# A change to a kernel

A Trainium2 kernel in raw Bass. Each change is traced through the code before it is run; then its result is given, and at the end why.

## The reference

~~~python
import numpy as np
import jax
import jax.numpy as jnp
def _softmax(x, axis=-1):
    return jax.nn.softmax(x, axis=axis)
def _gelu(x):
    return jax.nn.gelu(x, approximate=True)
def _silu(x):
    return jax.nn.silu(x)
def _sigmoid(x):
    return jax.nn.sigmoid(x)
def _layernorm(x, axis=-1, eps=1e-05):
    m = jnp.mean(x, axis=axis, keepdims=True)
    v = jnp.var(x, axis=axis, keepdims=True)
    return (x - m) / jnp.sqrt(v + eps)
def _scatter_add(tgt, idx, src, axis=0):
    return tgt.at[idx].add(src)
def _segment_sum(src, seg, n):
    return jax.ops.segment_sum(src, seg, n)
kernel_name = 'mk_xattn_ffn_d1_seqx_r8_2c07eb'
def setup_inputs(seed: int=0):
    np.random.seed(seed)
    _w = jnp.asarray
    def _rec_inputs():
        import jax
        import jax.numpy as jnp
        _rk = jax.random.key(seed)
        x = 7.22e-05 + 1 * jax.random.normal(jax.random.fold_in(_rk, 1), (16, 56, 256), jnp.float32)
        _lenS = 56 - jax.random.randint(jax.random.fold_in(_rk, 7), (16,), 0, max(1, 56 // 4) + 1, jnp.int32)
        _lenS2 = 1500 - jax.random.randint(jax.random.fold_in(_rk, 8), (16,), 0, max(1, 1500 // 4) + 1, jnp.int32)
        _ctx_512P = jax.random.normal(jax.random.fold_in(_rk, 11), (16, 16, 64), jnp.float32)
        _ctx_512c = jax.random.dirichlet(jax.random.fold_in(_rk, 511), 0.3 * jnp.ones((16,), jnp.float32), (16, 1500))
        _ctx_512t = jnp.einsum('bsk,bkd->bsd', _ctx_512c, _ctx_512P)
        _ctx_512t = _ctx_512t * jax.lax.rsqrt(jnp.mean(jnp.square(_ctx_512t)) + 1e-12) * 0.953939
        ctx_512 = -0.000514642 + 1.00011 * (_ctx_512t + 0.3 * jax.random.normal(jax.random.fold_in(_rk, 611), (16, 1500, 64), jnp.float32))
        return (x, ctx_512)
    x, ctx_512 = _rec_inputs()
    def _L0_xattn_setup():
        import jax, jax.numpy as jnp
        import numpy as np
        B, S, H, NH, L = (2, 256, 256, 16, 64)
        HD = H // NH
        key = jax.random.key(seed)
        k1, k2, k3, k4, k5 = jax.random.split(key, 5)
        scale = 0.02
        return {'q': jax.random.normal(k1, (B, S, H), dtype=jnp.float32), 'latent_kv': jax.random.normal(k2, (B, S, L), dtype=jnp.float32), 'Wq': jax.random.normal(k3, (H, H), dtype=jnp.float32) * scale, 'Wkv_expand': jax.random.normal(k4, (2 * H, L), dtype=jnp.float32) * scale, 'Wout': jax.random.normal(k5, (H, H), dtype=jnp.float32) * scale}
    _L0_xattn_all = _L0_xattn_setup()
    _L0_xattn_in = {k: v for k, v in _L0_xattn_all.items() if k in ('Wq', 'Wkv_expand', 'Wout')}
    del _L0_xattn_all
    def _L0_ffn_setup():
        import jax, jax.numpy as jnp
        import numpy as np
        EPS = 1e-05
        def _quant_weight(w):
            scale = jnp.mean(jnp.abs(w)) + EPS
            wq = jnp.clip(jnp.round(w / scale), -1.0, 1.0)
            return (wq, scale)
        def _quant_act(x):
            s = jnp.max(jnp.abs(x), axis=-1, keepdims=True) / 127.0 + EPS
            xq = jnp.clip(jnp.round(x / s), -128.0, 127.0)
            return (xq, s)
        def _qlinear(x, w):
            wq, ws = _quant_weight(w)
            xq, xs = _quant_act(x)
            y = jnp.einsum('bsi,oi->bso', xq, wq)
            return y * xs * ws
        key = jax.random.key(seed)
        k1, k2, k3, k4 = jax.random.split(key, 4)
        H, I = (256, 1024)
        x = jax.random.normal(k1, (4, 512, H), dtype=jnp.float32)
        w_gate = jax.random.normal(k2, (I, H), dtype=jnp.float32) * (1.0 / np.sqrt(H))
        w_up = jax.random.normal(k3, (I, H), dtype=jnp.float32) * (1.0 / np.sqrt(H))
        w_down = jax.random.normal(k4, (H, I), dtype=jnp.float32) * (1.0 / np.sqrt(I))
        return {'x': x, 'w_gate': w_gate, 'w_up': w_up, 'w_down': w_down}
    _L0_ffn_all = _L0_ffn_setup()
    _L0_ffn_in = {k: v for k, v in _L0_ffn_all.items() if k in ('w_gate', 'w_up', 'w_down')}
    del _L0_ffn_all
    return {'x': x, 'ctx_512': ctx_512, 'L0_xattn_Wq': _L0_xattn_in['Wq'], 'L0_xattn_Wkv_expand': _L0_xattn_in['Wkv_expand'], 'L0_xattn_Wout': _L0_xattn_in['Wout'], 'L0_ffn_w_gate': _L0_ffn_in['w_gate'], 'L0_ffn_w_up': _L0_ffn_in['w_up'], 'L0_ffn_w_down': _L0_ffn_in['w_down']}
def reference(x, ctx_512, L0_xattn_Wq, L0_xattn_Wkv_expand, L0_xattn_Wout, L0_ffn_w_gate, L0_ffn_w_up, L0_ffn_w_down):
    import jax
    import jax.numpy as jnp
    def _L0_xattn_ref(q, latent_kv, Wq, Wkv_expand, Wout):
        import jax, jax.numpy as jnp
        import numpy as np
        B, S, H, NH, L = (2, 256, 256, 16, 64)
        HD = H // NH
        b, sq, _ = q.shape
        sk = latent_kv.shape[1]
        qp = q @ Wq.T
        kv = latent_kv @ Wkv_expand.T
        k, v = jnp.split(kv, 2, axis=-1)
        qh = qp.reshape(b, sq, NH, HD).transpose(0, 2, 1, 3)
        kh = k.reshape(b, sk, NH, HD).transpose(0, 2, 1, 3)
        vh = v.reshape(b, sk, NH, HD).transpose(0, 2, 1, 3)
        inv_sqrt_d = 1.0 / jnp.sqrt(jnp.float32(HD))
        scores = jnp.einsum('bhqd,bhkd->bhqk', qh, kh) * inv_sqrt_d
        causal = jnp.tril(jnp.ones((sq, sk), dtype=bool))
        scores = jnp.where(causal, scores, jnp.finfo(scores.dtype).min)
        attn = jax.nn.softmax(scores, axis=-1)
        out = jnp.einsum('bhqk,bhkd->bhqd', attn, vh)
        out = out.transpose(0, 2, 1, 3).reshape(b, sq, H)
        return out @ Wout.T
    def _L0_ffn_ref(x, w_gate, w_up, w_down):
        import jax, jax.numpy as jnp
        import numpy as np
        EPS = 1e-05
        def _quant_weight(w):
            scale = jnp.mean(jnp.abs(w)) + EPS
            wq = jnp.clip(jnp.round(w / scale), -1.0, 1.0)
            return (wq, scale)
        def _quant_act(x):
            s = jnp.max(jnp.abs(x), axis=-1, keepdims=True) / 127.0 + EPS
            xq = jnp.clip(jnp.round(x / s), -128.0, 127.0)
            return (xq, s)
        def _qlinear(x, w):
            wq, ws = _quant_weight(w)
            xq, xs = _quant_act(x)
            y = jnp.einsum('bsi,oi->bso', xq, wq)
            return y * xs * ws
        gate = jax.nn.silu(_qlinear(x, w_gate))
        up = _qlinear(x, w_up)
        return _qlinear(gate * up, w_down)
    x = x + _L0_xattn_ref(_layernorm(x, axis=-1), ctx_512, L0_xattn_Wq, L0_xattn_Wkv_expand, L0_xattn_Wout)
    x = x + _L0_ffn_ref(_layernorm(x, axis=-1), L0_ffn_w_gate, L0_ffn_w_up, L0_ffn_w_down)
    return x
_drawn_inputs = setup_inputs
def setup_inputs(seed=0):
    import zlib
    import numpy as np
    out = dict(_drawn_inputs(seed))
    spreads = {}
    factors = {'L0_xattn_Wq': 62.609}
    for name, (base, spread) in spreads.items():
        noise = np.random.default_rng([zlib.crc32(name.encode()), seed]).standard_normal(out[name].shape)
        drawn = base * np.exp(spread * noise) if base else spread * noise
        out[name] = jnp.asarray(drawn.astype(out[name].dtype))
    for name, factor in factors.items():
        out[name] = (out[name] * factor).astype(out[name].dtype)
    return out
~~~

## The kernel

This version passes the check below. Parts that the changes do not touch are left out, as marked.

~~~python
from contextlib import ExitStack
from concourse import mybir
F32, BF16, F16 = mybir.dt.float32, mybir.dt.bfloat16, mybir.dt.float16
ALU = mybir.AluOpType
ACT = mybir.ActivationFunctionType
AX_X = mybir.AxisListType.X
P = 128
EPS = 1e-5
NEG = -3.0e38
MAGIC = 1.5 * 2.0 ** 23
CODED = MAGIC + 0x4600
NT_SLOT0 = 8
GU0 = NT_SLOT0
# ... lines 14 to 41 stand in the diff
           ('gpsimd', 'gpsimd'), ('vector', 'vector')]
FINISHER = ['gpsimd', 'gpsimd', 'gpsimd', 'gpsimd', 'gpsimd', 'vector', 'vector']
def xattn_ffn(nc, x, ctx_512, wq, wkv, wout, w_gate, w_up, w_down, out):
    B, S, C = x.shape
    L = ctx_512.shape[2]
    I = w_gate.shape[0]
    HD = 16
    R = 3
    NB = 4
    NH = C // HD
    T = B * S
    NT = T // P
    HALVES = C // P
    NP = B // 2
# ... lines 56 to 61 stand in the diff
    NC8 = I // P
    GC = 512
    NG = I // GC
    HC = GC // P
    WN = I * C
    WF = WN // P
    PIECE = 1024
    NPIECE = WF // PIECE
    SCALE = float(HD) ** -0.5
# ... lines 71 to 80 stand in the diff
    for t in range(NT):
# ... lines 82 to 93 stand in the diff
    with ExitStack() as ctx:
        def sb(name, shape, dt=F32):
            return ctx.enter_context(nc.sbuf_tensor(name, shape, dt))
        def sem(name):
            return ctx.enter_context(nc.semaphore(name))
# ... lines 99 to 104 stand in the diff
        xn_sb = sb("xn_sb", [P, 4, C])
        xnT = sb("xnT", [P, HALVES, T])
        wqT = sb("wqT", [P, HALVES, C])
        woT = sb("woT", [P, HALVES, C])
        wkvT = sb("wkvT", [P, 2 * C])
        ctxT = sb("ctxT", [P, KT + Q - S])
# ... lines 111 to 120 stand in the diff
        ident_h = sb("ident_h", [P, P], F16)
# ... lines 122 to 128 stand in the diff
        table_in, table_out = sb("table_in", [P, 1]), sb("table_out", [P, 1])
        mean_w = sb("mean_w", [P, P])
# ... lines 131 to 146 left out
        warm = tern[:, 0, 0:512]
# ... lines 148 to 151 left out
        o_sb = sb("o_sb", [P, NT, C])
        g_sb = wf_sb[:, 0, :].rearrange("p (n i) -> p n i", n=2)
        h_int = wf_sb[:, 1, :].rearrange("p (n c i) -> p n c i", n=2, c=NG)
        SC = ctx.enter_context(nc.psum_tensor("sc", [P, 4, 512], F32))
# ... lines 156 to 162 stand in the diff
        const_ready = sem("const_ready")
        pads_ready = sem("pads_ready")
        max_ready, stats_ready = sem("max_ready"), sem("stats_ready")
        y_amax_ready, y_scale_ready = sem("y_amax_ready"), sem("y_scale_ready")
        h_amax_ready, h_scale_ready = sem("h_amax_ready"), sem("h_scale_ready")
# ... lines 168 to 174 stand in the diff
        exp_ready, rden_ready = sem("exp_ready"), sem("rden_ready")
        veps_ready, negm_ready, rstd_ready = sem("veps_ready"), sem("negm_ready"), sem("rstd_ready")
        y_ready = sem("y_ready")
        yint_ready = sem("yint_ready")
        asum_ready = sem("asum_ready")
        w_inv_ready = sem("w_inv_ready")
        w_int_ready, tern_ready = sem("w_int_ready"), sem("tern_ready")
        gu_written, silu_ready, h_ready = sem("gu_written"), sem("silu_ready"), sem("h_ready")
        gu_scale_ready = sem("gu_scale_ready")
        table_in_ready = sem("table_in_ready")
        warm_ready = sem("warm_ready")
        o_ready = sem("o_ready")
        r_ready = sem("r_ready")
# ... lines 188 to 191 left out
        def wait_read(eng, *jobs):
            for bank in range(NB):
                counts = [misc_no[j] // NB + 1 for j in jobs if misc_no[j] % NB == bank]
                if counts:
                    eng.wait_ge(misc_read[bank], max(counts))
# ... lines 197 to 202 left out
        CONSTS = ["ident", "minus_half", "head_mask", "sel", "causal", "ident_h"]
        def const(eng, name):
            eng.wait_ge(const_ready, CONSTS.index(name) + 1)
# ... lines 206 to 218 stand in the diff
            if ROUNDER[t][c] != engine:
                return
            eng.wait_ge(r_ready, t + 1)
            if t >= 2:
                eng.wait_ge(misc_written, misc_no[("ht", t - 2)] + 1)
            ops.tensor_scalar(h_int[:, t % 2, c, :], h_sb[:, t % 3, GC * c:GC * c + GC], r_tok[:, 1, t:t + 1], CODED,
                              ALU.mult, ALU.add).then_inc(hint_ready[engine, c], 1)
        block = ctx.enter_context(nc.Block())
        def load(eng, name):
            kind, i = name[:-1], int(name[-1])
            if kind == "x":
                a, b = X_PARTS[i]
                eng.dma_start(x_sb[:, a:b, :], x_v[:, a:b, :]).then_inc(x_in[i], 16)
            elif kind == "ctx":
# ... lines 233 to 241 stand in the diff
                eng.dma_start(wo_sb[:, :, :], wout.rearrange("(o p) c -> p o c", p=P)).then_inc(wo_in, 16)
            else:
                w = (w_gate, w_up, w_down)[i]
                eng.dma_start(wf_sb[:, i, :].rearrange("p (a c) -> p a c", c=w.shape[1]),
                              w.rearrange("(a p) c -> p a c", p=P)).then_inc(wf_in[i], 16)
        def read_misc(eng, copy, job):
            n = misc_no[job]
            kind, i = job[0], job[1]
            bank = MI[n % NB]
            eng.wait_ge(misc_written, n + 1)
            if kind == "wkvT":
                last = copy(wkvT[:, :], bank[:, :])
            elif kind == "ctxT":
                last = copy(ctxT[:, 0:KT], bank[:, 0:KT])
            elif kind == "k":
                last = copy(kT[:, i, job[2], :], bank[:, 0:KT])
            elif kind in ("wqT", "woT"):
                last = copy((wqT if kind == "wqT" else woT)[:, :, :],
                            bank[:, :].rearrange("p (i o) -> p i o", i=HALVES))
            elif kind == "xT":
                last = copy(xnT[:, :, P * i:P * i + P], bank[:, 0:C].rearrange("p (i o) -> p i o", i=HALVES))
            elif kind == "q":
                last = copy(qT[:, :, 4 * i:4 * i + 4, 0:S],
                            bank[:, 0:2 * CT].rearrange("p (i b q) -> p i b q", i=HALVES, q=S), scale=SCALE)
# ... lines 266 to 272 stand in the diff
                last = copy(w_scale[:, i:i + 1], bank[:, 0:1], bias=EPS)
# ... lines 274 to 280 stand in the diff
            elif kind == "ht":
                if i >= 2:
                    eng.wait_ge(misc_written, misc_no[("dn", i - 2)] + 1)
                last = copy(hT[:, i % 2, :, :], bank[:, :].bitcast(F16).rearrange("p (c q) -> p c q", c=NC8),
                            scale=256.0, bias=-1536.0)
            last.then_inc(misc_read[n % NB], 1)
# ... lines 287 to 304 left out
        def _(pool):
# ... lines 306 to 367 left out
            def widen_k(s):
                widen(pool, nc.gpsimd, s, "gpsimd")
# ... lines 370 to 375 left out
            def second_layer_norm(s):
                if s in OP_AT:
                    t = OP_AT[s]
                    if t >= 2:
                        pool.wait_ge(y_amax_ready, t - 1)
# ... lines 381 to 388 stand in the diff
                    nc.gpsimd.tensor_scalar(y_int[:, t % 2, :], y_sb[:, t % 2, :], r_tok[:, 0, t:t + 1], CODED,
                                            ALU.mult, ALU.add).then_inc(yint_ready, 1)
            def round_weights(s):
                for i in range(3 * NPIECE):
                    if s == ROUND_SLOTS[i]:
# ... lines 394 to 402 left out
            def add_residual(s):
                t = s - DN0
                if 0 <= t < NT and FINISHER[t] != "vector":
                    wait_read(pool, ("dn", t))
# ... lines 407 to 426 stand in the diff
            def load_tables(function):
                nc.scalar.activation(table_out[:, :], table_in[:, :], function)
            for name in ACT_LOADS:
                if name == "tables":
# ... lines 431 to 434 left out
            def copy(dst, src, scale=1.0, bias=0.0):
                return nc.scalar.activation(dst, src, ACT.Copy, scale=scale, bias=bias)
            read_misc_jobs(act, copy, "scalar", -1)
            def exponentials(s):
                u = s
                if 0 <= u < NP:
                    act.wait_ge(sub_ready, u + 1)
                    nc.scalar.activation(probs[:, u % R, :, 0:S], probs[:, u % R, :, 0:S],
                                         ACT.Exp).then_inc(exp_ready, 1)
            def load_silu_tables(s):
                if s == NP - 1:
# ... lines 446 to 451 stand in the diff
                    read_misc(act, copy, ("tr", u, 0))
                    read_misc(act, copy, ("tr", u, 1))
            def sum_magnitudes(s):
                if s in ABS_SLOTS:
                    w = ABS_SLOTS.index(s)
# ... lines 457 to 480 left out
            def scale_down_product(s):
                t = s - DN0
                if 0 <= t < NT and FINISHER[t] != "vector":
                    n = misc_no[("dn", t)]
                    act.wait_ge(misc_written, n + 1)
                    act.wait_ge(dn_scale_ready, t + 1)
# ... lines 487 to 499 stand in the diff
                silu_gate(s, 1)
                read_gated(s)
                scale_down_product(s)
        @block.vector
        def _(dve):
            def copy(dst, src, scale=None, bias=None):
                if bias is not None:
                    return nc.vector.tensor_scalar(dst, src, 1.0, bias, ALU.mult, ALU.add)
                if scale is not None:
                    return nc.vector.tensor_scalar(dst, src, scale, 1.0, ALU.mult, ALU.mult)
                return nc.vector.tensor_copy(dst, src)
            nc.vector.memset(table_in[:, :], 0.0).then_inc(table_in_ready, 1)
# ... lines 512 to 522 stand in the diff
                    dve.wait_ge(x_in[x_part(t)], 16)
                    nc.vector.bn_stats(stats[:, t, :], x_sb[:, t, :]).then_inc(stats_ready, 1)
                for t in range(first, last):
                    dve.wait_ge(stats_ready, t + 1)
                    nc.vector.bn_aggr(mv[:, t, :], stats[:, t, :]).then_inc(mv_ready, 1)
            def scores_of(u):
# ... lines 529 to 534 stand in the diff
            for job in misc[-1]:
                if reader(job) == "vector" and job != ("ctxT", 0):
                    read_misc(dve, copy, job)
            widen(dve, nc.vector, -1, "vector")
            def read_misc_banks(s):
                read_misc_jobs(dve, copy, "vector", s)
            def score_maxima(s):
                u = s
                if u < NP:
                    dve.wait_ge(scores_written, u + 1)
                    nc.vector.tensor_reduce(mx[:, u % R, :].rearrange("p (r h) -> p r h", r=2), scores_of(u), axis=AX_X,
                                            op=ALU.max).then_inc(max_ready, 1)
            def subtract_maxima(s):
                u = s
                if u < NP:
                    dve.wait_ge(max_ready, u + 1)
                    if u >= R:
                        dve.wait_ge(misc_written, misc_no[("tr", u - R, 1)] + 1)
                    nc.vector.tensor_tensor(probs[:, u % R, :, 0:S].rearrange("p (r h) k -> p r h k", r=2),
                                            scores_of(u),
                                            mx[:, u % R, :].rearrange("p (r h) -> p r h", r=2)[:, :, :, None]
# ... lines 556 to 570 stand in the diff
                    if s == at:
                        ln1_moments(4 + i, 5 + i)
            def widen_k(s):
                widen(dve, nc.vector, s, "vector")
            def add_attention(s):
                if s in OP_AT:
                    t = OP_AT[s]
                    n = misc_no[("op", t)]
                    dve.wait_ge(misc_written, n + 1)
                    nc.vector.tensor_tensor(x_sb[:, t, :], MI[n % NB][:, 0:C], x_sb[:, t, :],
                                            ALU.add).then_inc(misc_read[n % NB], 1)
# ... lines 582 to 586 left out
            def second_moments(s):
                if s in OP_AT:
                    t = OP_AT[s]
# ... lines 590 to 614 stand in the diff
                                            ALU.mult).then_inc(gu_scale_ready, 1)
            def invert_weight_scale(s):
                for w in range(3):
                    if s == MEAN_SLOTS[w]:
                        wait_read(dve, ("mean", w))
                        nc.vector.reciprocal(w_inv[:, w:w + 1], w_scale[:, w:w + 1]).then_inc(w_inv_ready, 1)
# ... lines 621 to 655 left out
            def add_down_product(s):
                t = s - DN0
                if 0 <= t < NT:
                    if FINISHER[t] != "vector":
                        return
                    n = misc_no[("dn", t)]
                    dve.wait_ge(misc_written, n + 1)
                    dve.wait_ge(dn_scale_ready, t + 1)
# ... lines 664 to 684 stand in the diff
                second_stats(s)
                gate_up_scales(s)
# ... lines 687 to 693 stand in the diff
                gated_scales(s)
# ... lines 695 to 699 left out
        def _(pe):
            def mm(*a, **k):
                return nc.tensor.matmul(*a, **k)
            def take_bank(job):
                n = misc_no[job]
                if n >= NB:
                    pe.wait_ge(misc_read[n % NB], n // NB)
                return MI[n % NB]
            def write_values(i):
# ... lines 709 to 714 left out
                for b in range(VB):
                    c0 = S * (VB * i + b)
                    for half in range(2):
                        rows = slice(Q * half, Q * half + Q)
                        for par in range(2):
                            last = mm(both[half][Q * par:Q * par + Q, P * b:P * b + P], ctxT[rows, c0:c0 + Q],
                                      wv[rows, par, :, :], start=True, stop=True)
                            if b == VB - 1 and par == 1:
                                last.then_inc(misc_written, 1)
            def write_misc(job):
                kind, i = job[0], job[1]
                if kind == "v":
                    if i < 2:
                        write_values(i)
                    return
# ... lines 730 to 741 stand in the diff
                elif kind == "k":
                    hf = job[2]
                    rows = slice(Q * i, Q * i + Q)
                    wait_read(pe, ("wkvT", 0), ("ctxT", 0))
                    last = mm(bank[:, 0:KT], wkvT[rows, P * hf:P * hf + P], ctxT[rows, 0:KT], start=True, stop=True)
                elif kind in ("wqT", "woT"):
                    pe.wait_ge(wq_in if kind == "wqT" else wo_in, 16)
# ... lines 749 to 776 left out
                last.then_inc(misc_written, 1)
            def scores(s):
# ... lines 779 to 785 left out
                if u == 0:
                    const(pe, "causal")
# ... lines 788 to 794 stand in the diff
                        out_ = SC[Q * par:Q * par + Q, b + r, 0:2 * CT].rearrange("p (h k) -> p h k", k=S)
                        mm(out_, sel[rows, :], causal[rows, None, :].to_broadcast([Q, 2 * RH, S]), start=True, stop=False)
                for hf in range(HALVES):
                    for r in range(2):
                        rows = slice(Q * r, Q * r + Q)
                        for par in range(2):
                            c0 = S * (2 * j + par)
                            out_ = SC[Q * par:Q * par + Q, b + r, CT * hf:CT * hf + CT]
                            last = mm(out_.rearrange("p (h k) -> p h k", k=S), qT[rows, hf, 2 * u + par, :],
                                      k_wide[rows, c, hf, :, c0:c0 + S], start=False, stop=(hf == HALVES - 1))
                last.then_inc(scores_written, 1)
            def transpose_probabilities(s):
                u = s - 1
                if 0 <= u < NP:
                    pe.wait_ge(exp_ready, u + 1)
                    for r in range(2):
                        bank = take_bank(("tr", u, r))
                        for m in range(4):
                            h0 = 2 * RH * r + 2 * m
                            last = nc.tensor.transpose(bank[:, P * m:P * m + P],
                                                       probs[:, u % R, h0:h0 + 2, :].rearrange("p h k -> p (h k)"),
                                                       ident[:, :])
                        last.then_inc(misc_written, 1)
            def products_with_v(s):
                u = s - 1
# ... lines 820 to 842 stand in the diff
                if 0 <= t < NT:
                    for w in range(2):
                        j = 4 * t + 2 * c + w
                        if j == 0:
                            pe.wait_ge(sub_ready, NP)
# ... lines 848 to 853 left out
                        for a in range(HALVES):
# ... lines 855 to 865 stand in the diff
            def output_projection(s):
                if s in OP_AT:
# ... lines 868 to 874 stand in the diff
                    last.then_inc(misc_written, 1)
            def transpose_gated(s):
                t = s - HT0
                if 0 <= t < NT:
# ... lines 879 to 886 left out
                    last.then_inc(misc_written, 1)
            def down_projection(s):
                t = s - DN0
                if 0 <= t < NT:
                    bank = take_bank(("dn", t))
# ... lines 892 to 894 left out
                    for c in range(NC8):
                        last = mm(bank[:, 0:C], hT[:, t % 2, c, :], wdT[:, :, c, :],
                                  start=(c == 0), stop=(c == NC8 - 1))
# ... lines 898 to 911 stand in the diff
                transpose_gated(s)
                down_projection(s)
_INS = ["x", "ctx_512", "L0_xattn_Wq", "L0_xattn_Wkv_expand", "L0_xattn_Wout",
# ... lines 915 to 933 left out
~~~

## The check

Each version is built for the chip and then run in the instruction-level simulator with its race detector on. The run must end, and the outputs must be finite and agree with the reference within bounds. A version can fail by a data race, a semaphore race, a deadlock, NaN or inf, wrong values, a read of memory that it has not written, or a refusal by the build. The simulator fills memory that was never written with NaN and refuses most reads of bytes that still belong to an earlier tile. The race detector takes semaphore waits and drains, with what follows from them, as order. Queue order serves between TensorE's matmuls and transposes, except in the row-tile case below; on another engine it does not order a compute instruction's write after an earlier compute instruction's read, whatever the distance. It also counts as data races, when nothing orders them, two engines on one PSUM bank and 32-partition quadrant, reads included; two matmuls from different row tiles of one tiling mode into one bank and quadrant; and two Pool instructions in which different Q7 cores both read or both write the same 16 partitions, the cores being counted from each operand's start partition. A wait on an engine's compute instruction covers its earlier compute instructions. Most reads of SBUF or PSUM bytes last written under another tensor's name are refused, padding included.

## Change 1, to the kernel above

~~~diff
--- before.py
+++ after.py
@@ -14,28 +14,29 @@
 HT0 = GU0 + 2
 DN0 = HT0 + 1
 OP_SLOTS = [3, 4, 5, 6, 7, 8, 9]
-Y_SLOTS = [4, 5, 6, 7, 8, 9, 10]
+AMAX_SLOTS = [4, 5, 6, 7, 8, 9, 10]
 XQ_SLOTS = [5, 6, 7, 8, 9, 10, 11]
 LN1_SLOTS = [0, 0, 1]
-ABS_SLOTS = [1, 2, 3]
-MEAN_SLOTS = [2, 3, 4]
-ROUND_SLOTS = [3, 3, 4, 4, 5, 5]
-SIGN_SLOTS = [3, 4, 4, 5, 6, 6]
-WARM_PRODUCTS = 7
+ABS_SLOTS = [0, 1, 2]
+MEAN_SLOTS = [1, 2, 3]
+ROUND_SLOTS = [2, 2, 3, 4, 4, 5]
+SIGN_SLOTS = [3, 3, 4, 5, 5, 6]
+WARM_PRODUCTS = 9
+WARM_MORE = {('wkvT', 0): 3, ('ctxT', 0): 2}
 X_PARTS = [(0, 2), (2, 4), (4, 7)]
-SYNC_LOADS = ['x0', 'ctx0', 'ctx2', 'x1', 'wq0', 'x2', 'f0', 'f1', 'wo0', 'f2']
-ACT_LOADS = ['wkv0', 'wkv1', 'ctx1', 'ctx3', 'tables']
-MISC_JOBS = {-1: [('wkvT', 0), ('ctxT', 0), ('k', 0, 0), ('k', 0, 1), ('wqT', 0), ('xT', 0), ('xT', 1), ('q', 0),
-                  ('xT', 2), ('xT', 3)],
-             0: [('v', 0), ('v', 2), ('q', 1)],
-             1: [('k', 1, 0), ('k', 1, 1), ('xT', 4)],
-             2: [('v', 1), ('v', 3), ('woT', 0)],
-             3: [('xT', 5), ('q', 2)],
-             4: [('xT', 6)],
-             5: [('q', 3)]}
-VECTOR_READS = [('ctxT', 0), ('xT', 1), ('xT', 4), ('woT', 0)]
+SYNC_LOADS = ['x0', 'ctx0', 'ctx1', 'x1', 'x2', 'f0', 'wo0', 'f1', 'f2']
+ACT_LOADS = ['wkv0', 'wq0', 'ctx2', 'ctx3', 'tables']
+MISC_JOBS = {-1: [('wkvT', 0), ('ctxT', 0), ('wqT', 0), ('k', 0, 0), ('k', 0, 1), ('xT', 0), ('xT', 1), ('q', 0)],
+             0: [('v', 0), ('v', 2), ('xT', 2), ('xT', 3), ('q', 1)],
+             1: [('k', 1, 0), ('k', 1, 1), ('xT', 4), ('xT', 5), ('woT', 0)],
+             2: [('v', 1), ('v', 3), ('q', 2)],
+             3: [('xT', 6)],
+             4: [('q', 3)]}
+VECTOR_READS = [('ctxT', 0), ('xT', 1), ('k', 0, 1), ('woT', 0)]
+KEY_GROUPS = [[(0, 1), (1, 2), (2, 4)], [(0, 2), (2, 4)]]
 WIDENINGS = {(-1, 'vector'): [(0, 0, 0), (0, 1, 0)],
-             (0, 'gpsimd'): [(0, 0, 1), (0, 1, 1)],
+             (-1, 'gpsimd'): [(0, 0, 1), (0, 1, 1)],
+             (0, 'gpsimd'): [(0, 0, 2), (0, 1, 2)],
              (2, 'gpsimd'): [(1, 0, 0), (1, 1, 0)],
              (3, 'gpsimd'): [(1, 0, 1), (1, 1, 1)]}
 ROUNDER = [('gpsimd', 'gpsimd'), ('gpsimd', 'gpsimd'), ('gpsimd', 'gpsimd'), ('gpsimd', 'gpsimd'), ('gpsimd', 'gpsimd'),
@@ -56,6 +57,7 @@
     PJ = NP // 2
     Q = 64
     RH = Q // HD
+    HV = HD + 1
     CT = 2 * 2 * S
     KT = PJ * 2 * S
     VB = 4
@@ -71,10 +73,10 @@
     assert T % P == 0 and S <= Q and HALVES == 2 and NG == 2 and KT <= 512 and NT == 7 and L == Q and NP == GU0
     SLOTS = DN0 + NT
     OP_AT = {s: t for t, s in enumerate(OP_SLOTS)}
-    Y_AT = {s: t for t, s in enumerate(Y_SLOTS)}
-    for slots in (OP_SLOTS, Y_SLOTS, LN1_SLOTS, ABS_SLOTS, MEAN_SLOTS, ROUND_SLOTS, SIGN_SLOTS):
+    AMAX_AT = {s: t for t, s in enumerate(AMAX_SLOTS)}
+    for slots in (OP_SLOTS, AMAX_SLOTS, LN1_SLOTS, ABS_SLOTS, MEAN_SLOTS, ROUND_SLOTS, SIGN_SLOTS):
         assert slots == sorted(slots)
-    assert len(OP_AT) == len(Y_AT) == NT and LN1_SLOTS[-1] < OP_SLOTS[0]
+    assert len(OP_AT) == len(AMAX_AT) == NT and LN1_SLOTS[-1] < OP_SLOTS[0]
     misc = {s: list(MISC_JOBS.get(s, [])) for s in range(-1, SLOTS)}
     for w in range(3):
         misc[MEAN_SLOTS[w]] += [("mean", w)]
@@ -82,12 +84,13 @@
         misc[XQ_SLOTS[t]] += [("xqT", t)]
     misc_no = {job: n for n, job in enumerate(misc[-1])}
     for s in range(SLOTS):
+        at_jobs = [("aT", s - 2)] if 0 <= s - 2 < NP else []
         tr_jobs = [("tr", s - 1, 0), ("tr", s - 1, 1)] if 0 <= s - 1 < NP else []
         op_jobs = [("op", OP_AT[s])] if s in OP_AT else []
         pv_jobs = [("pv", s - 1)] if 0 <= s - 1 < NP else []
         ht_jobs = [("ht", s - HT0)] if 0 <= s - HT0 < NT else []
         dn_jobs = [("dn", s - DN0)] if 0 <= s - DN0 < NT else []
-        for job in tr_jobs + op_jobs + misc[s] + pv_jobs + ht_jobs + dn_jobs:
+        for job in at_jobs + tr_jobs + misc[s] + op_jobs + pv_jobs + ht_jobs + dn_jobs:
             misc_no[job] = len(misc_no)
     def reader(job):
         return "vector" if job in VECTOR_READS else "scalar"
@@ -99,6 +102,7 @@
         x_sb = sb("x_sb", [P, NT, C])
         ctx_sb = sb("ctx_sb", [2 * S, PJ, 2, L])
         wq_sb = sb("wq_sb", [P, HALVES, C])
+        wkv_in_sb = sb("wkv_in_sb", [P, 4, L])
         wkv_sb = sb("wkv_sb", [P, 4, 2, L])
         wo_sb = sb("wo_sb", [P, HALVES, C])
         wf_sb = sb("wf_sb", [P, 3, WF])
@@ -111,10 +115,11 @@
         kT = sb("kT", [P, 2, HALVES, KT])
         k_wide = sb("k_wide", [P, 2, HALVES, RH, KT])
         qT = sb("qT", [P, HALVES, B, Q])
-        v_wide = sb("v_wide", [P, B, NH // 2, 2 * HD])
+        v_wide = sb("v_wide", [P, B, NH // 2, 2 * HV])
         probs = sb("probs", [P, R, NH, Q])
-        pT = sb("pT", [P, 2, 2, 4 * P])
-        rden = sb("rden", [P, 2, 2 * 2 * S])
+        pT = sb("pT", [P, 2, NH // 2 * 2 * S + Q - S])
+        rden = sb("rden", [P, 2, NH])
+        attn = sb("attn", [P, 2, C])
         attnT = sb("attnT", [P, HALVES, T])
         mx = sb("mx", [P, R, NH])
         ident = sb("ident", [P, P])
@@ -122,7 +127,6 @@
         sel = sb("sel", [P, Q], BF16)
         causal = sb("causal", [P, S], BF16)
         head_mask = sb("head_mask", [P, 2 * RH])
-        ones_wide = sb("ones_wide", [P, 2 * HD])
         parity_mask = sb("parity_mask", [P, 2])
         minus_half = sb("minus_half", [P, 2])
         minus_magic = sb("minus_magic", [P, 1])
@@ -156,7 +160,8 @@
         MI = [ctx.enter_context(nc.psum_tensor(f"bank{i}", [P, 512], F32)) for i in range(NB)]
         x_in = [sem(f"x_in{i}") for i in range(len(X_PARTS))]
         ctx_in = sem("ctx_in")
-        wkv_in, wq_in, wo_in = sem("wkv_in"), sem("wq_in"), sem("wo_in")
+        ctx2_in = sem("ctx2_in")
+        wkv_in, wq_in, wo_in, wkv_ready = sem("wkv_in"), sem("wq_in"), sem("wo_in"), sem("wkv_ready")
         wf_in = [sem(f"wf_in{i}") for i in range(3)]
         wt_in = [sem(f"wt_in{i}") for i in range(3)]
         out_done = sem("out_done")
@@ -168,7 +173,7 @@
         dn_scale_ready = sem("dn_scale_ready")
         mv_ready = sem("mv_ready")
         xn_ready, yn_ready = sem("xn_ready"), sem("yn_ready")
-        kw_ready = [[sem(f"kw_ready{c}{h}") for h in range(2)] for c in range(2)]
+        kw_ready = [[sem(f"kw_ready{c}{g}") for g in range(len(KEY_GROUPS[c]))] for c in range(2)]
         misc_written = sem("misc_written")
         misc_read = [sem(f"misc_read{i}") for i in range(NB)]
         scores_written, sub_ready = sem("scores_written"), sem("sub_ready")
@@ -206,13 +211,15 @@
         def x_part(t):
             return next(i for i, (a, b) in enumerate(X_PARTS) if a <= t < b)
         def widen(eng, ops, slot, engine):
-            for c, hf, h in WIDENINGS.get((slot, engine), []):
-                cols = slice(CT * h, CT * h + CT)
+            for c, hf, g in WIDENINGS.get((slot, engine), []):
+                j0, j1 = KEY_GROUPS[c][g]
+                cols = slice(2 * S * j0, 2 * S * j1)
+                n = 2 * S * (j1 - j0)
                 const(eng, "head_mask")
                 wait_read(eng, ("k", c, hf))
-                ops.tensor_tensor(k_wide[:, c, hf, :, cols], kT[:, c, hf, None, cols].to_broadcast([P, RH, CT]),
-                                  head_mask[:, 0:RH, None].to_broadcast([P, RH, CT]),
-                                  ALU.mult).then_inc(kw_ready[c][h], 1)
+                ops.tensor_tensor(k_wide[:, c, hf, :, cols], kT[:, c, hf, None, cols].to_broadcast([P, RH, n]),
+                                  head_mask[:, 0:RH, None].to_broadcast([P, RH, n]),
+                                  ALU.mult).then_inc(kw_ready[c][g], 1)
         x_v = x.rearrange("b s c -> (b s) c").rearrange("(t p) c -> p t c", p=P)
         out_v = out.rearrange("b s c -> (b s) c").rearrange("(t p) c -> p t c", p=P)
         def round_h(eng, ops, engine, t, c):
@@ -233,9 +240,9 @@
                 c, par = divmod(i, 2)
                 b0 = 2 * PJ * c + par
                 eng.dma_start(ctx_sb[S * par:S * par + S, :, c, :],
-                              ctx_512[b0:2 * PJ * (c + 1):2, 0:S, :].rearrange("b k l -> k b l")).then_inc(ctx_in, 16)
+                              ctx_512[b0:2 * PJ * (c + 1):2, 0:S, :].rearrange("b k l -> k b l")).then_inc((ctx_in, ctx2_in)[c], 16)
             elif kind == "wkv":
-                eng.dma_start(wkv_sb[:, :, i, :], wkv.rearrange("(o p) c -> p o c", p=P)).then_inc(wkv_in, 16)
+                eng.dma_start(wkv_in_sb[:, :, :], wkv.rearrange("(o p) c -> p o c", p=P)).then_inc(wkv_in, 16)
             elif kind == "wq":
                 eng.dma_start(wq_sb[:, :, :], wq.rearrange("(o p) c -> p o c", p=P)).then_inc(wq_in, 16)
             elif kind == "wo":
@@ -266,7 +273,7 @@
             elif kind == "v":
                 eng.wait_ge(pads_ready, 1)
                 for par in range(2):
-                    last = copy(v_wide[:, VB * i:VB * i + VB, :, HD * par:HD * par + HD],
+                    last = copy(v_wide[:, VB * i:VB * i + VB, :, HV * par:HV * par + HD],
                                 bank[:, :].rearrange("p (b h d) -> p b h d", b=VB, d=HD),
                                 scale=parity_mask[:, par:par + 1])
             elif kind == "mean":
@@ -274,7 +281,12 @@
             elif kind == "tr":
                 if i >= 2:
                     eng.wait_ge(misc_written, misc_no[("pv", i - 2)] + 1)
-                last = copy(pT[:, i % 2, job[2], :], bank[:, :])
+                n0 = 4 * 2 * S * job[2]
+                last = copy(pT[:, i % 2, n0:n0 + 4 * 2 * S].rearrange("p (m b q) -> p m b q", m=4, b=2),
+                            bank[:, :].rearrange("p (m b q) -> p m b q", m=4, b=2)[:, :, :, 0:S])
+            elif kind == "aT":
+                last = copy(attnT[:, :, 2 * S * i:2 * S * i + 2 * S].rearrange("p i (b q) -> p i b q", b=2),
+                            bank[:, 0:C].rearrange("p (i b q) -> p i b q", i=HALVES, b=2)[:, :, :, 0:S])
             elif kind == "xqT":
                 codes = bank[:, :].bitcast(F16)[:, 0:C].rearrange("p (i o) -> p i o", i=HALVES)
                 last = copy(xqT[:, i, :, :], codes, scale=256.0, bias=-1536.0)
@@ -381,8 +393,8 @@
                         pool.wait_ge(yint_ready, t - 1)
                     normalise(NT + t, t, y_sb[:, t % 2, :], yn_ready)
             def round_tokens(s):
-                if s in Y_AT:
-                    t = Y_AT[s]
+                if s in AMAX_AT:
+                    t = AMAX_AT[s]
                     pool.wait_ge(y_ready, t + 1)
                     if t >= 2:
                         pool.wait_ge(misc_written, misc_no[("xqT", t - 2)] + 1)
@@ -407,20 +419,20 @@
                     nc.gpsimd.tensor_tensor(o_sb[:, t, :], o_sb[:, t, :], x_sb[:, t, :],
                                             ALU.add).then_inc(o_ready, 1)
             for s in range(NT_SLOT0):
+                widen_k(s)
                 first_layer_norm(s)
                 round_tokens(s)
                 second_variance(s)
                 second_rstd(s)
                 second_layer_norm(s)
-                widen_k(s)
                 round_weights(s)
             for s in range(NT_SLOT0, SLOTS):
                 round_tokens(s)
                 second_variance(s)
                 second_rstd(s)
+                second_layer_norm(s)
                 round_gated(s, 0)
                 round_gated(s, 1)
-                second_layer_norm(s)
                 add_residual(s)
         @block.scalar
         def _(act):
@@ -446,6 +458,9 @@
                     load_tables(ACT.Silu)
             def read_misc_banks(s):
                 read_misc_jobs(act, copy, "scalar", s)
+            def read_attention(s):
+                if 0 <= s - 2 < NP:
+                    read_misc(act, copy, ("aT", s - 2))
             def read_probabilities(s):
                 u = s - 1
                 if 0 <= u < NP:
@@ -487,13 +502,15 @@
                     nc.scalar.activation(o_sb[:, t, :], MI[n % NB][:, 0:C], ACT.Copy,
                                          scale=s_out[:, 2, t:t + 1]).then_inc(misc_read[n % NB], 1)
             for s in range(NT_SLOT0):
+                read_attention(s)
                 read_probabilities(s)
+                exponentials(s)
                 read_misc_banks(s)
-                exponentials(s)
                 ternary_signs(s)
                 sum_magnitudes(s)
                 load_silu_tables(s)
             for s in range(NT_SLOT0, SLOTS):
+                read_attention(s)
                 read_probabilities(s)
                 read_misc_banks(s)
                 silu_gate(s, 0)
@@ -512,11 +529,13 @@
             nc.vector.memset(warm[:, :], 0.0).then_inc(warm_ready, 1)
             for par in range(2):
                 for half in range(2):
-                    nc.vector.memset(parity_mask[Q * half:Q * half + Q, par:par + 1], float(par == half))
-                    nc.vector.memset(ones_wide[Q * half:Q * half + Q, HD * par:HD * par + HD], float(par == half))
+                    rows = slice(Q * half, Q * half + Q)
+                    nc.vector.memset(parity_mask[rows, par:par + 1], float(par == half))
+                    nc.vector.memset(v_wide[rows, :, :, HV * par + HD:HV * par + HV], float(par == half))
             nc.vector.memset(minus_magic[:, :], -MAGIC)
             nc.vector.memset(qT[:, :, :, S:], 0.0)
             nc.vector.memset(ctxT[:, KT:], 0.0)
+            nc.vector.memset(pT[:, :, NH // 2 * 2 * S:], 1.0)
             nc.vector.memset(probs[:, :, :, S:], 0.0).then_inc(pads_ready, 1)
             def ln1_moments(first, last):
                 for t in range(first, last):
@@ -529,6 +548,9 @@
                 b = 2 * (u % 2)
                 return SC[:, b:b + 2, 0:2 * CT].rearrange("p r (h k) -> p r h k", k=S)
             ln1_moments(0, 2)
+            dve.wait_ge(wkv_in, 16)
+            nc.vector.tensor_copy(wkv_sb[:, :, :, :],
+                                  wkv_in_sb[:, :, None, :].to_broadcast([P, 4, 2, L])).then_inc(wkv_ready, 1)
             read_misc(dve, copy, ("ctxT", 0))
             ln1_moments(2, 4)
             nc.vector.memset(mean_w[:, :], 1.0 / WN).then_inc(pads_ready, 1)
@@ -556,15 +578,17 @@
                                             .to_broadcast([P, 2, NH // 2, S]),
                                             ALU.subtract).then_inc(sub_ready, 1)
             def divide_by_sums(s):
-                u = s - 1
+                u = s - 2
                 if 0 <= u < NP:
                     n = misc_no[("pv", u)]
+                    sums = MI[n % NB][:, 0:NH * HV].rearrange("p (h d) -> p h d", h=NH)
                     dve.wait_ge(misc_written, n + 1)
-                    nc.vector.reciprocal(rden[:, u % 2, :], MI[n % NB][:, 2 * 2 * S:4 * 2 * S]).then_inc(rden_ready, 1)
+                    nc.vector.reciprocal(rden[:, u % 2, :, None], sums[:, :, HD:HV]).then_inc(rden_ready, 1)
                     dve.wait_ge(rden_ready, u + 1)
-                    nc.vector.tensor_tensor(attnT[:, :, 2 * S * u:2 * S * u + 2 * S],
-                                            MI[n % NB][:, 0:2 * 2 * S].rearrange("p (i q) -> p i q", i=HALVES),
-                                            rden[:, u % 2, :].rearrange("p (i q) -> p i q", i=HALVES),
+                    if u >= 2:
+                        dve.wait_ge(misc_written, misc_no[("aT", u - 2)] + 1)
+                    nc.vector.tensor_tensor(attn[:, u % 2, :].rearrange("p (h d) -> p h d", h=NH), sums[:, :, 0:HD],
+                                            rden[:, u % 2, :, None].to_broadcast([P, NH, HD]),
                                             ALU.mult).then_inc(misc_read[n % NB], 1)
             def first_moments(s):
                 for i, at in enumerate(LN1_SLOTS):
@@ -590,25 +614,25 @@
                     dve.wait_ge(stats_ready, NT + t + 1)
                     nc.vector.bn_aggr(mv[:, NT + t, :], stats[:, NT + t, :]).then_inc(mv_ready, 1)
             def token_maxima(s):
-                if s in Y_AT:
-                    t = Y_AT[s]
+                if s in AMAX_AT:
+                    t = AMAX_AT[s]
                     dve.wait_ge(yn_ready, t + 1)
                     nc.vector.tensor_reduce(amax[:, 0, t:t + 1], y_sb[:, t % 2, :], axis=AX_X, op=ALU.max,
                                             apply_absolute_value=True).then_inc(y_amax_ready, 1)
             def token_scales(s):
-                if s in Y_AT:
-                    t = Y_AT[s]
+                if s in AMAX_AT:
+                    t = AMAX_AT[s]
                     dve.wait_ge(y_amax_ready, t + 1)
                     nc.vector.tensor_scalar(s_tok[:, 0, t:t + 1], amax[:, 0, t:t + 1], 1.0 / 127.0, EPS,
                                             ALU.mult, ALU.add).then_inc(y_scale_ready, 1)
             def invert_token_scales(s):
-                if s in Y_AT:
-                    t = Y_AT[s]
+                if s in AMAX_AT:
+                    t = AMAX_AT[s]
                     dve.wait_ge(y_scale_ready, t + 1)
                     nc.vector.reciprocal(r_tok[:, 0, t:t + 1], s_tok[:, 0, t:t + 1]).then_inc(y_ready, 1)
             def gate_up_scales(s):
-                if s in Y_AT:
-                    t = Y_AT[s]
+                if s in AMAX_AT:
+                    t = AMAX_AT[s]
                     dve.wait_ge(y_scale_ready, t + 1)
                     wait_read(dve, ("mean", 0), ("mean", 1))
                     nc.vector.tensor_tensor(s_out[:, 0:2, t], w_scale[:, 0:2], s_tok[:, 0, t:t + 1].to_broadcast([P, 2]),
@@ -664,21 +688,22 @@
                     nc.vector.scalar_tensor_tensor(o_sb[:, t, :], MI[n % NB][:, 0:C], s_out[:, 2, t:t + 1],
                                                    x_sb[:, t, :], ALU.mult, ALU.add).then_inc(misc_read[n % NB], 1)
             for s in range(NT_SLOT0):
+                divide_by_sums(s)
+                score_maxima(s)
                 token_maxima(s)
-                score_maxima(s)
+                subtract_maxima(s)
+                read_misc_banks(s)
+                first_moments(s)
                 token_scales(s)
-                subtract_maxima(s)
-                gate_up_scales(s)
                 invert_token_scales(s)
                 add_attention(s)
-                first_moments(s)
                 second_stats(s)
-                read_misc_banks(s)
+                gate_up_scales(s)
+                second_moments(s)
                 invert_weight_scale(s)
-                second_moments(s)
                 widen_k(s)
+            for s in range(NT_SLOT0, SLOTS):
                 divide_by_sums(s)
-            for s in range(NT_SLOT0, SLOTS):
                 token_maxima(s)
                 add_attention(s)
                 token_scales(s)
@@ -687,7 +712,6 @@
                 invert_token_scales(s)
                 second_moments(s)
                 read_misc_banks(s)
-                divide_by_sums(s)
                 gate_times_up(s, 0)
                 gate_times_up(s, 1)
                 gated_maxima(s)
@@ -730,12 +754,13 @@
                 bank = take_bank(job)
                 if kind == "wkvT":
                     const(pe, "ident")
-                    pe.wait_ge(wkv_in, 32)
+                    pe.wait_ge(wkv_ready, 1)
                     for o in range(4):
                         last = nc.tensor.transpose(bank[:, P * o:P * o + P],
                                                    wkv_sb[:, o, :, :].rearrange("p e l -> p (e l)"), ident[:, :])
                 elif kind == "ctxT":
-                    pe.wait_ge(ctx_in, 64)
+                    pe.wait_ge(ctx_in, 32)
+                    pe.wait_ge(ctx2_in, 32)
                     for j in range(PJ):
                         last = nc.tensor.transpose(bank[:, 2 * S * j:2 * S * j + 2 * S], ctx_sb[:, j, :, :].rearrange("p c l -> p (c l)"),
                                                    ident[0:2 * S, 0:2 * S])
@@ -788,7 +813,9 @@
                     pe.wait_ge(pads_ready, 1)
                 if u % 2 == 0:
                     wait_read(pe, ("q", u // 2))
-                    pe.wait_ge(kw_ready[c][j // 2], HALVES)
+                for g, (j0, _) in enumerate(KEY_GROUPS[c]):
+                    if j0 == j:
+                        pe.wait_ge(kw_ready[c][g], HALVES)
                 for r in range(2):
                     rows = slice(Q * r, Q * r + Q)
                     for par in range(2):
@@ -820,23 +847,21 @@
                 if 0 <= u < NP:
                     bank = take_bank(("pv", u))
                     wait_read(pe, ("tr", u, 0), ("tr", u, 1), ("v", u // 2))
-                    for r in range(2):
-                        for m in range(4):
-                            hf, jp = m // 2, 2 * r + m % 2
-                            mine = pT[:, u % 2, r, P * m:P * m + P]
-                            rows = slice(32 * jp, 32 * jp + 32)
-                            for par in range(2):
-                                c0 = 2 * S * hf + S * par
-                                mm(bank[rows, c0:c0 + S], v_wide[:, 2 * u + par, 4 * hf + jp, :],
-                                   mine[:, Q * par:Q * par + S], start=True, stop=True)
-                    for r in range(2):
-                        for m in range(4):
-                            hf, jp = m // 2, 2 * r + m % 2
-                            mine = pT[:, u % 2, r, P * m:P * m + P]
-                            rows = slice(32 * jp, 32 * jp + 32)
-                            c0 = 2 * 2 * S + 2 * S * hf
-                            last = mm(bank[rows, c0:c0 + 2 * S].rearrange("p (b q) -> p b q", q=S), ones_wide[:, :],
-                                      mine.rearrange("p (b q) -> p b q", q=Q)[:, :, 0:S], start=True, stop=True)
+                    for m in range(NH // 2):
+                        r, hf, e = m // 4, m % 4 // 2, m % 2
+                        jp = 4 * hf + 2 * r + e
+                        for par in range(2):
+                            c0 = 2 * S * m + S * par
+                            last = mm(bank[Q * par:Q * par + Q, 2 * HV * jp:2 * HV * jp + 2 * HV], pT[:, u % 2, c0:c0 + Q],
+                                      v_wide[:, 2 * u + par, jp, :], start=True, stop=True)
+                    last.then_inc(misc_written, 1)
+            def transpose_attention(s):
+                u = s - 2
+                if 0 <= u < NP:
+                    bank = take_bank(("aT", u))
+                    wait_read(pe, ("pv", u))
+                    for a in range(HALVES):
+                        last = nc.tensor.transpose(bank[:, P * a:P * a + P], attn[:, u % 2, P * a:P * a + P], ident[:, :])
                     last.then_inc(misc_written, 1)
             def gate_up(s, c):
                 t = s - GU0
@@ -855,11 +880,14 @@
                             last = mm(SC[:, j % 4, :], xqT[:, t, a, :], wT[:, w, HC * c:HC * c + HC, a, :],
                                       start=(a == 0), stop=(a == HALVES - 1))
                         last.then_inc(gu_written, 1)
+            def warm_up(n):
+                for _ in range(n):
+                    mm(SC[:, 3, :], warm[:, 0:P], warm[:, :], start=True, stop=True)
             pe.wait_ge(warm_ready, 1)
-            for _ in range(WARM_PRODUCTS):
-                mm(MI[2][:, :], warm[:, 0:P], warm[:, :], start=True, stop=True)
+            warm_up(WARM_PRODUCTS)
             for job in misc[-1]:
                 write_misc(job)
+                warm_up(WARM_MORE.get(job, 0))
             def misc_products(s):
                 for job in misc[s]:
                     write_misc(job)
@@ -868,7 +896,7 @@
                     t = OP_AT[s]
                     need = (P * (t + 1) - 1) // (2 * S)
                     bank = take_bank(("op", t))
-                    wait_read(pe, ("woT", 0), *[("pv", u) for u in range(need + 1)])
+                    wait_read(pe, ("woT", 0), *[("aT", u) for u in range(need + 1)])
                     for a in range(HALVES):
                         last = mm(bank[:, 0:C], attnT[:, a, P * t:P * t + P], woT[:, a, :],
                                   start=(a == 0), stop=(a == HALVES - 1))
@@ -898,14 +926,16 @@
                     last.then_inc(misc_written, 1)
             for s in range(NT_SLOT0):
                 scores(s)
+                transpose_attention(s)
                 transpose_probabilities(s)
+                misc_products(s)
                 output_projection(s)
-                misc_products(s)
                 products_with_v(s)
             for s in range(NT_SLOT0, SLOTS):
+                transpose_attention(s)
                 transpose_probabilities(s)
+                misc_products(s)
                 output_projection(s)
-                misc_products(s)
                 products_with_v(s)
                 gate_up(s, 0)
                 gate_up(s, 1)
~~~

### Trace

1. Hunks in order.
- Constants: `Y_SLOTS` becomes `AMAX_SLOTS`. The abs, mean, round and sign slots move one earlier. New are `WARM_MORE`, `KEY_GROUPS` and `(-1, 'gpsimd')` widenings. Loads and misc jobs are reordered.
- `HV = 17`. Numbering gains `aT` jobs, and misc jobs now precede `op`.
- Buffers: new `wkv_in_sb` and `attn`; `v_wide`, `pT` and `rden` are resized; `ones_wide` goes.
- Semaphores: `ctx2_in`, `wkv_ready`, and `kw_ready` per group.
- `widen` goes by group; the ctx and wkv loads and the `v`, `tr` and `aT` reads change.
- The Pool, ACT, DVE and PE slot orders change. `divide_by_sums` runs two slots after its probabilities.
- PE: the `pv` products are turned round, `transpose_attention` is new, and the warm products go to `SC[:, 3, :]`.

2. Numbering against issue order. Slot -1 is wkvT 0, ctxT 1, wqT 2, k00 3, k01 4, xT0 5, xT1 6, q0 7. Slot 0 is v0 8, v2 9, xT2 10, xT3 11, q1 12. Slot 1 is tr0 13-14, k1 15-16, xT4 17, xT5 18, woT 19, mean0 20, pv0 21. Slot 2 is aT0 22, tr1 23-24, v1 25, v3 26, q2 27, mean1 28, pv1 29. PE issues aT, tr, misc, op, pv in that order, then the ht and dn jobs, which agrees with the dictionary.

3. Bank waits, first trips. Is there a cycle? pv0 (21) needs 17, which ACT reads in slot 1 after `exponentials(1)`. That needs scores(1), at PE's slot head. aT0 (22) needs 18 and pv0's read. The read comes from DVE's slot 2 opening `divide_by_sums`, which needs only pv0 written. tr1 (23) needs 19, woT, read by DVE in slot 1 after subtract(1). v1 (25) needs 21, the same divide. No cycle.

4. Middle trips. Slot 3 is aT1 30, tr2 31-32, xT6 33, mean2 34, op0 35, pv2 36. xT6 needs 29 (pv1), divided at DVE's slot 3 head. Slot 4 is aT2 37, tr3 38-39, q3 40, op1 41, pv3 42. q3 needs 36, divided first in slot 4; 39 needs op0's read by `add_attention(3)`. In slot 5, xqT0 46 needs 42, again a slot-head divide. Moving the divide to the slot head is what keeps these free.

5. Last trips. Slot 8 is aT6 61, tr7 62-63, xqT3 64, op5 65, pv7 66. Slot 9 is aT7 67, xqT4 68, op6 69; slot 10's xqT5 70 needs 66, divided in slot 9. op t needs aT up to `(P*(t+1)-1)//112`: 1, 2, 3, 4, 5, 6, 7. Those jobs stand in slots 3 to 9, before each op. Satisfied.

6. Shapes of `pT`. The width is 8*112 + 8 = 904. The largest slice starts at 112*7+56 = 840 and ends at 904. A `tr` read fills 448 columns from `n0`, two reads fill 896, and the pad is `nc.vector.memset(pT[:, :, NH // 2 * 2 * S:], 1.0)`, before the `pads_ready` increment that PE waits on in scores(0). Every byte read is written.

7. Head order. probs index r*8 + hf*4 + 2e holds real head 8hf+4r+2e, and `jp = 4*hf+2*r+e` is its pair. The output columns 34*jp + 17*par + d put head 2jp+par at 17*(2jp+par). That matches `"p (h d) -> p h d"` with 272 columns, inside one 512-column bank.

8. The ones columns. `v_wide` columns 16 and 33 are memset to 1 on the matching 64-row half and 0 on the other. `v` copies write 0:16 and 17:33 with `parity_mask`, so all 34 are written. Rows k 56 to 63 of pT are zero from the probs pad, so each sum takes 56 keys. Query rows 56 to 63 use the next batch's probabilities or the 1.0 pad. Could a zero sum give inf there? No: exponentials sum above zero, and the pad gives 64.

9. `attn` and `rden` reuse. DVE's write of attn[u%2] waits for aT(u-2). The reciprocal's write of `rden` follows an earlier DVE read, which queue order does not cover. The chain is pv(u) after aT(u-2) on PE, which did `wait_read(pe, ("pv", u))` for u-2. DVE waits on pv(u), so that read is finished. Read-after-write is closed by `dve.wait_ge(rden_ready, u + 1)`.

10. PSUM rules for pv. All products have K=128, so one row tile; outputs start at partition 0 or 64, and each is `start=True, stop=True`. The Trainium skill's PSUM page says first_mm clears bits, not data, so neighbouring columns survive. The transposed `attn` has channels on partitions and (b, q) on columns, and the aT copy takes 0:S. `attnT` receives 112u onward.

11. Warm products in SC bank 3. Does a later 64-row scores(1) race with a 128-row product? Before scores(1), PE waits on reads of jobs written after the last warm product, so those products are complete. ACT's later `tern` writes follow the same misc waits.

12. Loads. wkv is one DMA of 16, then the DVE broadcast copy fills all [4,2,64], then `wkv_ready`. `ctx_in` receives ctx0 and ctx1, `ctx2_in` ctx2 and ctx3, and PE waits for 32 of each. No partial count is used.

13. Widening groups. c=0 has columns 0:112, 112:224, 224:448. scores(0), (1), (2) wait on groups 0, 1, 2; j=3 is inside group 2. Group 1 depends on a Pool call for slot -1. The Pool loop starts at 0, and Pool's prologue (306-367) and 370-375 are left out. DVE has its own explicit slot -1 call. If Pool lacked one, scores(1) would hang; the printed lines do not decide it.

14. Weight slots. abs 0,1,2 precede mean 1,2,3. Rounding of w0 in slot 2, w1 in 3 and 4, w2 in 4 and 5 follows each inversion. Signs 3,3,4,5,5,6 follow the rounds. In slot 4 ACT waits for Pool's slot 3 round, which needs DVE's slot 3 moments and op0, and op0 needs ACT's slot 3 opening aT1 read. Open.

15. Pool's moved `second_layer_norm` in slot 8 (t=5) needs `yint_ready` 4, reached by t=3's rounding in slot 7, and `y_amax_ready` 4, from DVE's slot 7. No later event is needed.

16. Space: +1024 wkv_in, +1024 v_wide, -960 pT, -1664 rden, +2048 attn, -128 ones_wide, net +1344 bytes. The total cannot be formed from the printed lines.

17. Weighing. No printed line yields a race, a cycle or an unwritten read. The riskiest new access is the pv products' 64-column read of `pT`, closed by the 1.0 pad memset and `pads_ready`. The remaining doubt is the unseen Pool call for slot -1, which would be a deadlock. The forecast is a pass.

Verdict before the run: it passes the check (chance of passing: 80 in 100).

### Result

The version passed the check.

## Why change 1 passed

A near version produced NaN or inf:

~~~text
NonfiniteError: rden has 256 nonfinite elements, 0.78125%
~~~

From that version to this one:

~~~diff
--- before.py
+++ after.py
@@ -536,5 +536,5 @@
             nc.vector.memset(qT[:, :, :, S:], 0.0)
             nc.vector.memset(ctxT[:, KT:], 0.0)
-            nc.vector.memset(pT[:, :, NH // 2 * 2 * S:], 0.0)
+            nc.vector.memset(pT[:, :, NH // 2 * 2 * S:], 1.0)
             nc.vector.memset(probs[:, :, :, S:], 0.0).then_inc(pads_ready, 1)
             def ln1_moments(first, last):
~~~

The weakest place is the spare query rows of the turned-round products. Each takes 64 columns, `pT[:, u % 2, c0:c0 + Q]`, although a batch has 56. For all but the last the extra 8 are probabilities from the next 56-column block: the pair's other batch for par=0, the next head pair's first batch for par=1. For m=7, par=1 they run from 840 to 904, so columns 896 to 903 are the pad, and output rows 120 to 127 of heads 14 and 15 come from it alone. `v_wide`'s ones column sums 64 keys of the pad. With `nc.vector.memset(pT[:, :, NH // 2 * 2 * S:], 1.0)` that sum is 64, its reciprocal is finite, and the aT copy drops these rows through `[:, :, :, 0:S]`.

With 0.0 the sum is 0 and `nc.vector.reciprocal(rden[:, u % 2, :, None], sums[:, :, HD:HV])` gives inf; the message names `rden`. Its 0.78125% equals 16 of 2048 in one buffer, or 32 of 4096 in both. The printed 256 is 16 times the 16 of one buffer: the multiply reads `rden[:, u % 2, :, None].to_broadcast([P, NH, HD])`, and HD is 16.

The rule is division by zero in the code plus the message's nonfinite check. Whether inf would spread through the transpose to kept rows is not run.

On a chip. No chip run of this version is shown, and a pass in the simulator leaves that open.

The trace in hindsight. The forecast was right. Step 8 decided it: it asked whether a zero sum could give inf and closed it with "the pad gives 64", which recounts correctly. Step 1 is false in part: the abs and mean slots all move one earlier, but `ROUND_SLOTS` keeps two of its six entries and `SIGN_SLOTS` keeps four. Step 8 is loose in calling the spare rows' source the next batch: for par=1 below m=7 it is the next head pair. Neither touches the verdict. Step 17 ranks the same `pT` read as riskiest and names the 1.0 pad memset and `pads_ready`; why the value 1.0 matters is given only in step 8. Recounted and agreeing: job numbers up to 70, the `need` values 1 to 7, slice end 904, 272 columns, net +1344 bytes. Step 13 rested on left-out Pool lines; the pass settles that the slot -1 widening is issued. Step 14's open chain and the unformed space total of step 16 are settled too, in the simulator and build.

To carry over. When products are widened over padding rows and their sums are then inverted, trace which bytes feed each padding row's sum: they must be written and, where an instruction such as the multiply here reads the inverse over those rows, must also make the divisor nonzero, even where a later copy drops the row.
